# A change to a kernel

A Trainium2 kernel in raw Bass. Each change is traced through the code before it is run; then its result is given, and at the end why.

## The inputs

From the reference program:

~~~python
kernel_name = 'mk_vit_tower_cls_d1_tok_img1024_r4_720e75'
~~~

The reference program's inputs, by name, type and shape:

~~~text
x: float32 [32, 3, 96, 96]
cls_tok: float32 [1, 1, 256]
L0_tok_W: float32 [256, 768]
L0_tok_b: float32 [256]
L0_tok_pos_embd: float32 [1, 36, 256]
L0_attn_Wq: float32 [256, 256]
L0_attn_Wk: float32 [256, 256]
L0_attn_Wv: float32 [256, 256]
L0_attn_Wo: float32 [256, 256]
L0_attn_Wg1: float32 [256, 16]
L0_attn_Wg2: float32 [16, 256]
L0_attn_ln_w: float32 [256]
L0_attn_ln_b: float32 [256]
L0_ffn_gate_weight: float32 [32, 256]
L0_ffn_gate_bias: float32 [32]
L0_ffn_w_gate: float32 [32, 256, 128]
L0_ffn_w_up: float32 [32, 256, 128]
L0_ffn_w_down: float32 [32, 128, 256]
L0_ffn_shared_w_gate: float32 [256, 128]
L0_ffn_shared_w_up: float32 [256, 128]
L0_ffn_shared_w_down: float32 [128, 256]
L0_ffn_anchor_w_gate: float32 [16, 256, 64]
L0_ffn_anchor_w_up: float32 [16, 256, 64]
L0_ffn_anchor_w_down: float32 [16, 64, 256]
~~~

## The kernel

This version passes the check below. Parts that the changes do not touch are left out, as marked.

~~~python
from contextlib import ExitStack
import numpy as np
import concourse.bass as bass
from concourse import mybir
F32 = mybir.dt.float32
I32 = mybir.dt.int32
U32 = mybir.dt.uint32
ALU = mybir.AluOpType
ACT = mybir.ActivationFunctionType
AX = mybir.AxisListType
P = 128
D = 256
KC = D // P
IMAGES, PATCHES = 32, 36
SEQ = PATCHES + 1
TOKENS = IMAGES * SEQ
PC = 3 * 16 * 16 // P
HEADS, HD = 16, 16
TT = 3 * SEQ
TP = 112
TILES = [TT] * (IMAGES // 3) + [IMAGES % 3 * SEQ]
NT = len(TILES)
BLOCKS = [[0, 1], [2, 3], [4, 5], [6, 7], [8, 9], [10]]
NB = len(BLOCKS)
BT = 2 * TT
SIZES = [sum(TILES[t] for t in tiles) for tiles in BLOCKS]
FIRST = [tiles[0] * TT for tiles in BLOCKS]
STRIPS = P // 32
PAIRS = HEADS // 2
EPS = 1e-5
EXPERTS, GROUPS, TOPK = 32, 4, 6
GE = EXPERTS // GROUPS
ANCHORS = 16
LISTS = EXPERTS + ANCHORS
CHOICES = TOPK + 1
RANKED = EXPERTS + 2
TAKEN = 2.0 ** 100
ROUTED_SCALE, ANCHOR_ALPHA = 0.2, 0.1
HIDDEN, ANCHOR_HIDDEN = P, P // 2
UP_COLS, ANCHOR_UP_COLS = KC * 2 * HIDDEN, KC * 2 * ANCHOR_HIDDEN
WX, ANCHOR_WX = UP_COLS + D, ANCHOR_UP_COLS + D
ANCHOR_COLS = ANCHORS * ANCHOR_WX
W_COLS = EXPERTS * WX + ANCHOR_COLS
LIST_ROWS = TOKENS
DUMMY_ROW = LISTS * LIST_ROWS
ROW = D + LISTS + 1
ROUTED_TILES = (TOKENS * TOPK + EXPERTS * (P - 1)) // P
ANCHOR_TILES = (TOKENS + ANCHORS * (P - 1)) // P
XT = ROUTED_TILES + ANCHOR_TILES
CH = 4
FILL_ROW = NT * TP
SUM_ROWS = 11 * P
EARLY_COLS = 19482
PIECES = [(0, 4), (4, 7), (7, 9), (9, 10), (10, NT)]
assert FILL_ROW + P <= SUM_ROWS
LATE_PIECES = 10
BIG = 3.0e38
assert CH == 4 and XT % CH == 0
def build(nc, pt, wt, posr, brow, wqkv, wo, wg1, wg2, lnwb, gwt, gbias, sgu, sd, wx,
          ident_c, cmask_c, turn_c, parity_c, cs_c, before_c, small_c, out):
    with ExitStack() as ctx:
        def sb(name, shape, dt=F32):
            return ctx.enter_context(nc.sbuf_tensor(name, shape, dt))
        def sem(name):
            return ctx.enter_context(nc.semaphore(name))
        W = sb("W", [P, W_COLS])
        taken = [W_COLS - EARLY_COLS]
        late = [taken[0]]
        def early(shape):
            n = int(np.prod(shape))
            v = W[:, taken[0]:taken[0] + n]
            taken[0] += n
            assert taken[0] <= W_COLS
            if len(shape) == 2:
                return v.rearrange("p (a b) -> p a b", b=shape[1])
            if len(shape) == 3:
                return v.rearrange("p (a b c) -> p a b c", b=shape[1], c=shape[2])
            return v
        patches = early([PC * TOKENS])
        w_patch = early([PC, D])
        posb = early([D])[0:TT]
        brow_sb = early([D])[0:TT]
        late.append(taken[0])
        w_qkv = early([KC, 3 * D])
        w_g2 = early([D])[0:HD]
        w_g1 = early([D])[0:HD]
        w_gate = early([KC, D])
        xn = early([2, D])
        xnT = early([KC, BT])
        qk = early([2 * KC, BT])
        rp = early([2 * KC, BT])
        q_two = early([2, KC, BT])
        v_pad = early([2, PAIRS, 3 * HD])
        gate_th = early([KC, BT])
        og = early([KC, BT])
        og_sq = early([KC, BT])
        w_o = early([KC, D])
        w_ow = early([KC, D])
        w_oc = early([KC, D + 1])
        b_wide = early([KC, P])
        bias_o = early([D])
        late.append(W_COLS)
        assert taken[0] == W_COLS, taken[0] - W_COLS
        ln_wb = sb("ln_wb", [P, KC, 2])
        w_route = sb("w_route", [P, KC, EXPERTS])
        bias_rt = sb("bias_rt", [P, EXPERTS])
        w_sgu = sb("w_sgu", [P, KC, D])
        w_sd = sb("w_sd", [P, D])
        ident = sb("ident", [P, P])
        causal = sb("causal", [TT, TT])
        turn = sb("turn", [P, P])
        parity = sb("parity", [P, 2])
        cossin = sb("cossin", [P, 2, SEQ])
        before = sb("before", [P, P])
        ones = sb("ones", [P, P])
        small = sb("small", [P, 3 * LISTS + 16 + 2])
        iota_l, base0, tri4, pcol = (small[:, 0:LISTS], small[:, LISTS:2 * LISTS],
                                     small[:, 2 * LISTS:2 * LISTS + 16], small[:, 2 * LISTS + 16:2 * LISTS + 17])
        w_start = small[:, 2 * LISTS + 17:3 * LISTS + 17]
        h = sb("h", [P, NT, D])
        xrow = sb("xrow", [P, NT, ROW])
        xrow_i = xrow[:, :, :].bitcast(I32)
        x2T = sb("x2T", [P, KC, TOKENS])
        s_gate = sb("s_gate", [P, 2, BT])
        s_hid = sb("s_hid", [P, 2, BT])
        e_sb = sb("e_sb", [P, 2 * HEADS * TT])
        energy = e_sb[:, :].rearrange("p (u h t) -> p u h t", u=2, h=HEADS)
        stats = sb("stats", [P, 2, 6])
        mv = sb("mv", [P, 3, 2, 2])
        nwt = sb("nwt", [P, 4, 3, 2])
        nwt_i = nwt[:, :, :, :].bitcast(I32)
        sig = sb("sig", [P, 2, EXPERTS])
        sc = sb("sc", [P, 2, RANKED])
        swept = sb("swept", [P, 2, RANKED])
        top8 = sb("top8", [P, 2 * GROUPS, 8])
        gs = sb("gs", [P, 3, 2 * GROUPS])
        cmp = sb("cmp", [P, 2, 2, GROUPS, GROUPS])
        tv = sb("tv", [P, 2, 8])
        ti = sb("ti", [P, 2, 8], U32)
        ai = sb("ai", [P, 2], U32)
        unit = sb("unit", [P, 2], U32)
        group_of = sb("group_of", [P, 2])
        chosen = sb("chosen", [P, 2, LISTS])
        base = sb("base", [P, LISTS])
        warm = sb("warm", [P, 1])
        least = sb("least", [P, 2 * GROUPS])
        fifth = sb("fifth", [P, 2])
        magic = sb("magic", [P, 3, 2])
        rnk = sb("rnk", [P, 2, LISTS])
        claimed = sb("claimed", [P, 2, LISTS])
        top_slots = sb("top_slots", [P, 2, 8])
        slot = sb("slot", [P, NT, 8], I32)
        dups = sb("dups", [P, P])
        wsum = sb("wsum", [P, 2, 2])
        cnt_i = sb("cnt_i", [P, LISTS], I32)
        tabf = sb("tabf", [P, 6, LISTS])
        tcol = sb("tcol", [P, 8])
        table = sb("table", [1, 3, P], I32)
        fresh = sb("fresh", [P, P])
        padrow = sb("padrow", [P, ROW])
        padrow_i = padrow[:, :].bitcast(I32)
        at = [0]
        def later(n):
            v = e_sb[:, at[0]:at[0] + n]
            at[0] += n
            assert at[0] <= 2 * HEADS * TT
            return v
        G = later(4 * ROW).rearrange("p (u r) -> p u r", u=4)
        GT = later(2 * D).rearrange("p (u k s) -> p u k s", u=2, k=KC)
        S = later(2 * P).rearrange("p (u s) -> p u s", u=2)
        H = later(2 * P).rearrange("p (u s) -> p u s", u=2)
        UPW = sb("UPW", [P, 2, UP_COLS])
        Y = later(4 * D).rearrange("p (u s) -> p u s", u=4)
        G_i = G.bitcast(I32)
        wcol = sb("wcol", [P, XT])
        tok_of = sb("tok_of", [P, XT], I32)
        tok = sb("tok", [P, CH], I32)
        sums = W[0:TP, 0:CH * NT * D].rearrange("p (c t d) -> p c t d", c=CH, t=NT)
        B = [ctx.enter_context(nc.psum_tensor(f"B{i}", [P, 512], F32)) for i in range(8)]
        rows_d = nc.dram_tensor("rows_d", [DUMMY_ROW + P, ROW], F32).ap()
        sums_d = [nc.dram_tensor(f"sums{c}_d", [SUM_ROWS, D], F32).ap() for c in range(CH)]
# ... lines 182 to 195 left out
        dchain = sem("dchain")
        ini, ini_d = sem("ini"), sem("ini_d")
        scat, scat_anchor, empty = sem("scat"), sem("scat_anchor"), sem("empty")
        cols_ok, table_ps, table_ok = sem("cols_ok"), sem("table_ps"), sem("table_ok")
# ... lines 200 to 202 left out
        added = [sem(f"added{c}") for c in range(CH)]
        meta_ok = sem("meta_ok")
        fin_ld = [(sem(f"fin_ld{q}a"), sem(f"fin_ld{q}b")) for q in range(len(PIECES))]
        fin_ok, fin_pair, out_st = sem("fin_ok"), sem("fin_pair"), sem("out_st")
        block = ctx.enter_context(nc.Block())
        def is_anchor(i, anchor):
            return i < ANCHOR_TILES if isinstance(i, int) else anchor
        def groups(eng, body):
            def straight(lo, hi):
                for i in range(lo, hi):
                    body(i, i, i < ANCHOR_TILES)
            def loop(lo, hi, anchor):
                with eng.Fori(lo // 4, hi // 4) as j:
                    for u in range(4):
                        body(4 * j + u, u + 4, anchor)
            last_anchor = (ANCHOR_TILES - 2) // 4 * 4
            first_routed = -(-(ANCHOR_TILES + 1) // 4) * 4
            straight(0, 4)
            loop(4, last_anchor, True)
            straight(last_anchor, first_routed)
            loop(first_routed, XT - 4, False)
            straight(XT - 4, XT)
        def entry(engine, q, i, top):
            return nc.values_load(table[0:1, q, bass.ds(i, 1)], engines=(engine,), min_val=0, max_val=top,
                                  skip_runtime_bounds_check_because="the table is computed within these bounds")
        def patch_view(b):
            lo = PC * FIRST[b]
            return patches[:, lo:lo + PC * SIZES[b]].rearrange("p (c t) -> p c t", c=PC)
        def load_chunk(eng, c):
            n = SIZES[0]
            eng.dma_start(w_patch[:, c, :], wt[:, c, :]).then_inc(chunk[c], 16)
            eng.dma_start(patches[:, c * n:(c + 1) * n], pt[:, c * n:(c + 1) * n]).then_inc(chunk[c], 16)
        def stage(j):
            return tuple(b if 0 <= b < NB else None for b in (j + 1, j, j - 1, j - 2))
        def within(b, t):
            return t - BLOCKS[b][0], (t - BLOCKS[b][0]) * TT
        @block.sync
        def _(sp):
            for c in range(0, PC, 2):
                load_chunk(sp, c)
            for dst, src in ((posb, posr), (brow_sb, brow)):
                sp.dma_start(dst[:, :], src).then_inc(ld["first"], 16)
            for dst, src in ((w_g1, wg1), (w_g2, wg2)):
                sp.dma_start(dst[:, :], src).then_inc(ld["gates"], 16)
            for dst, src in ((ident, ident_c), (small, small_c)):
                sp.dma_start(dst[:, :], src).then_inc(ld["consts"], 16)
            def load_patches(b):
                lo = PC * FIRST[b]
                sp.dma_start(patches[:, lo:lo + PC * SIZES[b]], pt[:, lo:lo + PC * SIZES[b]]).then_inc(ld[f"patch{b}"], 16)
            load_patches(1)
            sp.dma_start(w_qkv[:, :, :], wqkv).then_inc(ld["consts"], 16)
            for dst, src in ((turn, turn_c), (parity, parity_c)):
                sp.dma_start(dst[:, :], src).then_inc(ld["consts"], 16)
            sp.dma_start(cossin[:, :, :], cs_c).then_inc(ld["consts"], 16)
            for dst, src in ((w_o, wo), (ln_wb, lnwb), (w_route, gwt), (w_sgu, sgu)):
                sp.dma_start(dst[:, :, :], src).then_inc(ld["rest"], 16)
            for dst, src in ((causal, cmask_c), (before, before_c), (bias_rt, gbias), (w_sd, sd)):
                sp.dma_start(dst[:, :], src).then_inc(ld["rest"], 16)
            for b in range(2, NB):
                load_patches(b)
            sp.wait_ge(ini, 5)
            sp.dma_start(rows_d[0:DUMMY_ROW, :].rearrange("(l r) n -> r l n", r=LIST_ROWS)[0:P, :, :],
                         padrow[:, :].unsqueeze(1).to_broadcast([P, LISTS, ROW])).then_inc(empty, 16)
            sp.dma_start(W[:, 0:late[0]], wx[:, 0:late[0]]).then_inc(ld["lists"], 16)
            for c in range(CH):
                sp.dma_start(sums_d[c].rearrange("(a p) n -> p a n", p=P),
                             padrow[:, 0:D].unsqueeze(1).to_broadcast([P, SUM_ROWS // P, D])).then_inc(ini_d, 16)
            sp.dma_start(rows_d[DUMMY_ROW:DUMMY_ROW + P, :], padrow[:, :]).then_inc(ini_d, 16)
            sp.wait_ge(h_emb, NB)
            sp.dma_start(W[:, late[0]:late[1]], wx[:, late[0]:late[1]]).then_inc(ld["late0"], 16)
            sp.wait_ge(h2_ok, NT)
            for p in range(LATE_PIECES):
                width = -(-(late[2] - late[1]) // LATE_PIECES)
                lo = late[1] + p * width
                hi = min(lo + width, late[2])
                sp.dma_start(W[:, lo:hi], wx[:, lo:hi]).then_inc(ld["late1"], 16)
            sp.wait_ge(scat_anchor, 16 * NT)
            sp.wait_ge(ini_d, 16 * (CH + 1))
            sp.wait_ge(table_ok, 1)
            def load_rows(i, u, anchor):
                if isinstance(i, int) and i == ANCHOR_TILES:
                    sp.wait_ge(scat, 16 * NT * TOPK)
                if not isinstance(i, int) or i >= 4:
                    sp.wait_ge(T_ps, i - 3)
                    sp.wait_ge(meta_ok, i - 3)
                else:
                    sp.wait_ge(av_ps, NT)
                row = entry(mybir.EngineType.SP, 1, i, DUMMY_ROW)
                sp.dma_start(G[:, u % 4, :], rows_d[bass.ds(row, P), :]).then_inc(g_ld[u % 4], 16)
            groups(sp, load_rows)
            sp.wait_ge(D_ps, XT)
            for q, (lo, hi) in enumerate(PIECES):
                for c in range(CH):
                    if q == 0:
                        sp.wait_ge(added[c], 16 * (XT // CH))
                    by_partition = sums_d[c][0:FILL_ROW, :].rearrange("(p t) n -> p t n", t=NT)
                    sp.dma_start(sums[:, c, lo:hi, :], by_partition[:, lo:hi, :]).then_inc(fin_ld[q][c // 2], 16)
            out_v = out.rearrange("(p t) n -> p t n", t=NT)
            for q, (lo, hi) in enumerate(PIECES):
                sp.wait_ge(fin_ok, q + 1)
                sp.dma_start(out_v[:, lo:hi, :], h[0:TP, lo:hi, :]).then_inc(out_st, 16)
            sp.wait_ge(out_st, 16 * len(PIECES))
        @block.gpsimd
        def _(pool):
            pool.memset(ones[:, :], 1.0).then_inc(ini, 1)
            pool.memset(padrow[:, 0:ROW - 1], 0.0)
            pool.iota(padrow_i[:, ROW - 1:ROW], pattern=[[0, 1]], base=FILL_ROW, channel_multiplier=1).then_inc(ini, 1)
            pool.memset(xrow[:, :, D + EXPERTS:D + LISTS], ANCHOR_ALPHA)
            pool.iota(xrow_i[:, :, ROW - 1], pattern=[[1, NT]], base=0, channel_multiplier=NT).then_inc(ini, 1)
            pool.memset(h[:, :, :], 0.0).then_inc(ini, 1)
            pool.memset(v_pad[:, :, :, :], 0.0).then_inc(ini, 1)
            pool.wait_ge(ini, 5)
            pool.wait_ge(empty, 16)
            def scatter(t, choices, done):
                n = TILES[t]
                for j in choices:
                    pool.indirect_dma_start(rows_d, bass.IndirectOffsetOnAxis(ap=slot[0:n, t, j:j + 1], axis=0),
                                            xrow[0:n, t, :], None).then_inc(done, 16)
            half = CHOICES // 2 + 1
            for b, tiles in enumerate(BLOCKS[:-1]):
                pool.wait_ge(slot_ok, b + 1)
                for t in tiles:
                    scatter(t, [0], scat_anchor)
                for t in tiles:
                    scatter(t, range(1, half if t == NT - 2 else CHOICES), scat)
            pool.wait_ge(slot_ok, NB)
            scatter(NT - 1, [0], scat_anchor)
            for t in (NT - 2, NT - 1):
                scatter(t, range(half if t == NT - 2 else 1, CHOICES), scat)
            def add_rows(i, u, anchor):
                c = u % CH
                pool.wait_ge(Y_ok, i + 1)
                pool.nop(nofuse=True)
                pool.indirect_dma_start(sums_d[c], bass.IndirectOffsetOnAxis(ap=tok[:, c:c + 1], axis=0),
                                        Y[:, c, :], None, compute_op=ALU.add).then_inc(added[c], 16)
            groups(pool, add_rows)
            for q, (lo, hi) in enumerate(PIECES):
                pool.wait_ge(fin_ld[q][1], 16 * 2)
                pool.tensor_tensor(sums[:, 2, lo:hi, :], sums[:, 2, lo:hi, :], sums[:, 3, lo:hi, :],
                                   ALU.add).then_inc(fin_pair, 1)
        @block.tensor
        def _(pe):
            def embed(b, i, lo=0, hi=PC):
                t, at = BLOCKS[b][i], i * TT
                if b and lo == 0:
                    pe.wait_ge(ld[f"patch{b}"], 16)
                if i == 0 and b and lo == 0:
                    pe.wait_ge(h_emb, b)
                    if b == 2:
                        pe.wait_ge(fold_ok, 1)
                for c in range(lo, hi):
                    if b == 0 and i == 0:
                        pe.wait_ge(chunk[c], 32)
                    m = pe.matmul(B[0][0:TILES[t], i * D:(i + 1) * D], patch_view(b)[:, c, at:at + TILES[t]],
                                  w_patch[:, c, :], start=c == 0, stop=c == PC - 1)
                if i == len(BLOCKS[b]) - 1 and hi == PC:
                    m.then_inc(emb_ps, 1)
            def fold():
                pe.wait_ge(ld["rest"], 16 * 8)
                pe.wait_ge(ini, 5)
                pe.wait_ge(wide_ok, 1)
                pe.wait_ge(h_emb, 2)
                for k in range(KC):
                    pe.matmul(B[0][:, 0:D], ones[:, :], w_ow[:, k, :], start=k == 0, stop=k == KC - 1)
                for k in range(KC):
                    m = pe.matmul(B[3][:, 0:D], b_wide[:, k, :], w_o[:, k, :], start=k == 0, stop=k == KC - 1)
                m.then_inc(fold_ps, 1)
            def normed_transposes(b):
                pe.wait_ge(xn_ok, BLOCKS[b][-1] + 1)
                if b >= 2:
                    pe.wait_ge(x2T_ok, b - 1)
                for t in BLOCKS[b]:
                    i, at = within(b, t)
                    n = TILES[t]
                    for k in range(KC):
                        m = pe.transpose(B[1][:, k * BT + at:k * BT + at + n], xn[0:n, i, k * P:(k + 1) * P], ident[0:n, 0:n])
                m.then_inc(xnT_ps, 1)
            def project_heads(b):
                n = SIZES[b]
                pe.wait_ge(xnT_ok, b + 1)
                for half in range(2):
                    for c in range(KC):
                        lo = half * D + c * P
                        for k in range(KC):
                            m = pe.matmul(B[4 + half][:, c * BT:c * BT + n], w_qkv[:, k, lo:lo + P], xnT[:, k, 0:n],
                                          start=k == 0, stop=k == KC - 1)
                    m.then_inc(qk_ps, 1)
            def project_values(b):
                for t in BLOCKS[b]:
                    i, at = within(b, t)
                    for k in range(KC):
                        m = pe.matmul(B[6][0:TILES[t], i * D:(i + 1) * D], xnT[:, k, at:at + TILES[t]],
                                      w_qkv[:, k, 2 * D:3 * D], start=k == 0, stop=k == KC - 1)
                m.then_inc(v_ps, 1)
            def gate_weights():
                pe.wait_ge(ld["gates"], 16 * 2)
                for k in range(KC):
                    m = pe.matmul(B[2][:, k * D:(k + 1) * D], w_g1[:, k * P:(k + 1) * P], w_g2[:, :], start=True, stop=True)
                m.then_inc(wg_ps, 1)
            def rotate(b):
                n = SIZES[b]
                for half in range(2):
                    pe.wait_ge(qk_ok, 2 * b + half + 1)
                    for c in range(KC):
                        m = pe.matmul(B[4 + half][:, c * BT:c * BT + n], turn[:, :], qk[:, half * KC + c, 0:n],
                                      start=True, stop=True)
                    m.then_inc(rot_ps, 1)
# ... lines 410 to 418 left out
            def energies(b, t):
                (_, at), n = within(b, t), TILES[t]
                pe.wait_ge(qh_ok, b + 1)
                if b >= 1:
                    pe.wait_ge(h2_ok, BLOCKS[b][0])
                for k in range(KC):
                    for r in range(STRIPS):
                        strip = slice(32 * r, 32 * r + 32)
                        if t and k == 0:
                            pe.wait_ge(en_ok, 4 * t - 3 + r)
                        m = pe.matmul(B[4 + r][0:n, 2 * k * n:2 * (k + 1) * n], qk[strip, KC + k, at:at + n],
                                      q_two[strip, :, k, at:at + n], start=True, stop=True)
                        if k == KC - 1:
                            m.then_inc(en_ps, 1)
            def stay_busy(n):
                for _ in range(n):
                    pe.matmul(B[3][:, 0:D], w_patch[:, 0, 0:P], w_patch[:, 0, :], start=True, stop=True)
            def attend(b, t):
                (i, at), n = within(b, t), TILES[t]
                pe.wait_ge(en_ok, 4 * t + 4)
                pe.wait_ge(v_ok, t + 1)
                pe.wait_ge(gate_ok, b + 1)
                for k in range(KC):
                    for odd in range(2):
                        for r in range(STRIPS):
                            v = v_pad[0:n, i, STRIPS * k + r, HD * odd:HD * odd + 2 * HD]
                            m = pe.matmul(B[2][32 * r:32 * r + 32, k * BT + at:k * BT + at + n], v,
                                          energy[0:n, i, 4 * r + 2 * k + odd, 0:n], start=odd == 0, stop=odd == 1,
                                          tile_position=(0, 32 * r))
                m.then_inc(av_ps, 1)
            def out_project(b):
# ... lines 450 to 454 left out
                for t in BLOCKS[b]:
                    (i, at), n = within(b, t), TILES[t]
                    for k in range(KC):
                        pe.matmul(B[3 + 4 * i][0:n, 0:D + 1], og[:, k, at:at + n], w_oc[:, k, :], start=k == 0, stop=k == KC - 1)
                    pe.wait_ge(sq_ok, b + 1)
                    for k in range(KC):
                        m = pe.matmul(B[3 + 4 * i][0:n, D + 1:D + 2], og_sq[:, k, at:at + n], ones[:, 0:1],
                                      start=k == 0, stop=k == KC - 1)
                    m.then_inc(wo_ps, 1)
            def second_transposes(b):
                pe.wait_ge(x2_ok, BLOCKS[b][-1] + 1)
                if b:
                    pe.wait_ge(slot_ok, b)
                for t in BLOCKS[b]:
                    (_, at), n = within(b, t), TILES[t]
                    for k in range(KC):
                        m = pe.transpose(B[1][:, k * BT + at:k * BT + at + n], xrow[0:n, t, k * P:(k + 1) * P], ident[0:n, 0:n])
                m.then_inc(x2T_ps, 1)
            def route(b):
# ... lines 474 to 481 left out
            def rank(b):
# ... lines 483 to 486 left out
                for i, t in enumerate(tiles):
                    n, own = TILES[t], slice(i * LISTS, (i + 1) * LISTS)
                    pe.matmul(bank[0:TT, own], before[0:n, 0:TT], chosen[0:n, i, :], start=True, stop=i == 0)
                    if i:
                        pe.matmul(bank[0:TT, own], ones[0:TT, 0:TT], chosen[0:TT, 0, :], start=False, stop=True)
                for i, t in enumerate(tiles):
                    n = TILES[t]
                    m = pe.matmul(bank[:, 2 * LISTS:3 * LISTS], ones[0:n, :], chosen[0:n, i, :], start=i == 0,
                                  stop=i == len(tiles) - 1)
                m.then_inc(rank_ps, 1)
            def shared_up(b):
                n, r, bank = SIZES[b], FIRST[b], B[4 + b % 2]
                if b < 2:
                    pe.wait_ge(en_ok, 4 * NT)
                else:
                    pe.wait_ge(sh_ok, b - 1)
# ... lines 503 to 507 left out
            def shared_down(b):
# ... lines 509 to 513 left out
                for t in BLOCKS[b]:
                    (i, at), n = within(b, t), TILES[t]
                    m = pe.matmul(B[3 * (b % 2)][0:n, i * D:(i + 1) * D], s_hid[:, b % 2, at:at + n], w_sd[:, :],
                                  start=True, stop=True)
                m.then_inc(sd_ps, 1)
            def table_rows():
                pe.wait_ge(cols_ok, 1)
                for q in range(3):
                    pe.matmul(B[6][0:1, q * P:(q + 1) * P], tcol[:, q:q + 1], ident[:, :], start=True, stop=True)
                pe.matmul(B[6][:, 3 * P:4 * P], ones[:, :], dups[:, :], start=True, stop=True).then_inc(table_ps, 1)
# ... lines 524 to 585 left out
            def turn_rows(i, u):
                pe.wait_ge(g_ld[u % 4], (i - u % 4) * 4 + 16)
                for k in range(KC):
                    m = pe.transpose(B[u % 2][:, k * P:(k + 1) * P], G[:, u % 4, k * P:(k + 1) * P], ident[:, :])
                m.then_inc(T_ps, 1)
            def up(i, u, anchor):
                pe.wait_ge(gt_ok, i + 1)
                pe.wait_ge(upw_ok, i + 1)
                parts = 1 if anchor else 2
                for m in range(parts):
                    for k in range(KC):
                        at = (k * parts + m) * P
                        mm = pe.matmul(B[2 + u % 2][:, m * P:(m + 1) * P], UPW[:, u % 2, at:at + P], GT[:, u % 2, k, :],
                                       start=k == 0, stop=k == KC - 1)
                mm.then_inc(U_ps, 1)
            def down(i, u, anchor):
                size, at = (ANCHOR_WX, ANCHOR_UP_COLS) if anchor else (WX, UP_COLS)
                e = entry(mybir.EngineType.PE, 0, i, (ANCHOR_COLS if anchor else W_COLS) - size)
                if isinstance(i, int) and i == ANCHOR_TILES:
                    pe.wait_ge(ld["late0"], 16)
                    pe.wait_ge(ld["late1"], 16 * LATE_PIECES)
                pe.wait_ge(H_ok, i + 1)
                pe.matmul(B[6 + u % 2][:, 0:D], H[:, u % 2, :], W[:, bass.ds(e, size)][:, at:at + D],
                          start=True, stop=True).then_inc(D_ps, 1)
            def list_tile(i, u, anchor):
                up(i, u, anchor)
                if not isinstance(i, int) or i + 2 < XT:
                    turn_rows(i + 2, u + 2)
                if not isinstance(i, int) or i >= 1:
                    down(i - 1, u - 1, is_anchor(i - 1, anchor))
# ... lines 616 to 620 left out
        def _(act):
            for c in range(1, PC, 2):
                load_chunk(act, c)
            def widen():
                act.wait_ge(ld["rest"], 16 * 8)
                act.wait_ge(ini, 5)
                for k in range(KC):
                    act.activation(w_ow[:, k, :], w_o[:, k, :], ACT.Copy, scale=ln_wb[:, k, 0:1])
                for k in range(KC):
                    m = act.activation(b_wide[:, k, :], ones[:, :], ACT.Copy, scale=ln_wb[:, k, 1:2])
                m.then_inc(wide_ok, 1)
            def fold_bias():
                act.wait_ge(fold_ps, 1)
                act.copy(bias_o[:, :], B[3][:, 0:D]).then_inc(bias_ok, 1)
            def normal(dst, src, t, b, w, done):
                n, i = TILES[t], t - BLOCKS[b][0]
                act.activation(dst, src, ACT.Identity, scale=nwt[0:n, 1, w, i:i + 1], bias=nwt[0:n, 3, w, i:i + 1]).then_inc(done, 1)
            def two_chunks(bank, n):
                return bank[:, 0:KC * BT].rearrange("p (k t) -> p k t", k=KC)[:, :, 0:n]
            def first_norm(b):
                act.wait_ge(ln_ok, b + 1)
                for t in BLOCKS[b]:
                    normal(xn[0:TILES[t], t - BLOCKS[b][0], :], h[0:TILES[t], t, :], t, b, 2, xn_ok)
            def normed_copy(b):
                act.wait_ge(xnT_ps, b + 1)
                act.copy(xnT[:, :, 0:SIZES[b]], two_chunks(B[1], SIZES[b])).then_inc(xnT_ok, 1)
# ... lines 647 to 657 left out
            def gate_tanh(b):
                act.wait_ge(gate_ps, b + 1)
                act.activation(gate_th[:, :, 0:SIZES[b]], two_chunks(B[2], SIZES[b]), ACT.Tanh, scale=0.5).then_inc(gate_ok, 1)
            def split_heads(b):
                act.wait_ge(rope_ok, b + 1)
                for odd in range(2):
                    m = act.activation(q_two[:, odd, :, 0:SIZES[b]], qk[:, 0:KC, 0:SIZES[b]], ACT.Copy,
                                       scale=parity[:, odd:odd + 1])
                m.then_inc(qh_ok, 1)
            def squares(b):
                act.wait_ge(og_ok, b + 1)
                act.activation(og_sq[:, :, 0:SIZES[b]], og[:, :, 0:SIZES[b]], ACT.Square).then_inc(sq_ok, 1)
            def second_norm(b):
                act.wait_ge(ln_ok, b + 3)
                for t in BLOCKS[b]:
                    normal(xrow[0:TILES[t], t, 0:D], h[0:TILES[t], t, :], t, b, 1, x2_ok)
            def second_copy(b):
                act.wait_ge(x2T_ps, b + 1)
                act.copy(x2T[:, :, FIRST[b]:FIRST[b] + SIZES[b]], two_chunks(B[1], SIZES[b])).then_inc(x2T_ok, 1)
            def scores(b):
                act.wait_ge(rt_ps, b + 1)
                for t in BLOCKS[b]:
                    i, n = t - BLOCKS[b][0], TILES[t]
                    m = act.activation(sig[0:n, i, :], B[3][0:n, i * EXPERTS:(i + 1) * EXPERTS], ACT.Sigmoid)
                m.then_inc(rt_ok, 1)
            def shared_silu(b):
                act.wait_ge(su_ps, b + 1)
                if b >= 2:
                    act.wait_ge(sh_ok, b - 1)
                act.activation(s_gate[:, b % 2, 0:SIZES[b]], B[4 + b % 2][:, 0:SIZES[b]], ACT.Silu).then_inc(ss_ok, 1)
            act.wait_ge(ini, 1)
            act.activation(warm[:, :], ones[:, 0:1], ACT.Silu)
            act.wait_ge(wg_ps, 1)
# ... lines 691 to 717 left out
            def list_weights(i, anchor):
                size = ANCHOR_WX if anchor else WX
                top = (ANCHOR_COLS if anchor else W_COLS) - size
                return W[:, bass.ds(entry(mybir.EngineType.Activation, 0, i, top), size)]
            def copy_up(weights, u, anchor):
                n = ANCHOR_UP_COLS if anchor else UP_COLS
                act.copy(UPW[:, u % 2, 0:n], weights[:, 0:n]).then_inc(upw_ok, 1)
# ... lines 725 to 738 left out
            def weigh(i, u):
                act.wait_ge(D_ps, i + 1)
                act.wait_ge(meta_ok, i + 1)
                if not isinstance(i, int) or i >= CH:
                    act.wait_ge(added[u % 4], (i - u % 4) * (16 // CH))
                act.copy(tok[:, u % 4:u % 4 + 1], tok_of[:, bass.ds(i, 1)])
                act.activation(Y[:, u % 4, :], B[6 + u % 2][:, 0:D], ACT.Copy, scale=wcol[:, bass.ds(i, 1)]).then_inc(Y_ok, 1)
            act.wait_ge(ld["lists"], 16)
            act.wait_ge(table_ok, 1)
# ... lines 748 to 752 left out
        def _(dve):
            count = [0]
            def mark(ins):
                count[0] += 1
                ins.then_inc(dchain, 1)
                return count[0]
            def until(n):
                dve.wait_ge(dchain, n)
            def step(ins):
                until(mark(ins))
# ... lines 763 to 771 left out
            def first_guess(w0, w1):
                return mark(dve.scalar_tensor_tensor(nwt_i[:, 1, w0:w1, :], nwt_i[:, 0, w0:w1, :], -0.5, magic[:, w0:w1, :],
                                                     ALU.mult, ALU.add))
            def root_square(w0, w1):
                y = nwt[:, 1, w0:w1, :]
                return mark(dve.scalar_tensor_tensor(nwt[:, 2, w0:w1, :], y, -0.5, y, ALU.mult, ALU.mult))
            def root_times(w0, w1):
                a = nwt[:, 2, w0:w1, :]
                return mark(dve.tensor_tensor(a, a, nwt[:, 0, w0:w1, :], ALU.mult))
            def root_better(w0, w1):
                y = nwt[:, 1, w0:w1, :]
                return mark(dve.scalar_tensor_tensor(y, nwt[:, 2, w0:w1, :], 1.5, y, ALU.add, ALU.mult))
            def inverse_roots(w0, w1):
                until(first_guess(w0, w1))
                for _ in range(3):
                    until(root_square(w0, w1))
                    until(root_times(w0, w1))
                    until(root_better(w0, w1))
            def norms(ahead):
                if ahead is not None:
                    dve.wait_ge(xn_ok, BLOCKS[ahead][-1] + 1)
                step(dve.scalar_tensor_tensor(nwt[:, 0, 1:3, :], mv[:, 1:3, :, 1], EPS,
                                              ones[:, 0:4].rearrange("p (w i) -> p w i", w=2), ALU.add, ALU.mult))
                inverse_roots(1, 3)
                dve.scalar_tensor_tensor(nwt[:, 3, 1:3, :], mv[:, 1:3, :, 0], -1.0, nwt[:, 1, 1:3, :],
                                         ALU.mult, ALU.mult).then_inc(ln_ok, 1)
# ... lines 798 to 824 left out
            def sweep(b):
                k, n = len(BLOCKS[b]), TT
                for u in range(k):
                    dve.match_replace(swept[0:n, u, :], tv[0:n, u, :], sc[0:n, u, :], TAKEN)
                for u in range(k):
                    m = dve.max_index(ti[0:n, u, :], tv[0:n, u, :], sc[0:n, u, :])
                return mark(m)
            def take_experts(b):
                k, n = len(BLOCKS[b]), TT
                dve.scalar_tensor_tensor(chosen[0:n, 0:k, 0:EXPERTS], swept[0:n, 0:k, 0:EXPERTS], TAKEN,
                                         ones[0:n, 0:k * EXPERTS].rearrange("p (k e) -> p k e", k=k), ALU.is_equal, ALU.mult)
                return mark(dve.tensor_tensor(ai[0:n, 0:k], ti[0:n, 0:k, 2], unit[0:n, 0:k], ALU.logical_shift_right))
            def anchor_number(b):
                k, n = len(BLOCKS[b]), TT
                return mark(dve.tensor_copy(group_of[0:n, 0:k], ai[0:n, 0:k]))
            def take_anchors(b):
                k, n = len(BLOCKS[b]), TT
                dve.tensor_tensor(chosen[0:n, 0:k, EXPERTS:LISTS], group_of[0:n, 0:k].unsqueeze(2).to_broadcast([n, k, ANCHORS]),
                                  iota_l[0:n, 0:ANCHORS].unsqueeze(1).to_broadcast([n, k, ANCHORS]),
                                  ALU.is_equal).then_inc(ch_ok, 1)
            def raw_weights(b):
                t0, k, n = BLOCKS[b][0], len(BLOCKS[b]), TT
                dve.wait_ge(ch_ok, b + 1)
                return mark(dve.tensor_tensor(xrow[0:n, t0:t0 + k, D:D + EXPERTS], chosen[0:n, 0:k, 0:EXPERTS],
                                              sig[0:n, 0:k, :], ALU.mult))
            def weight_sums(b):
                t0, k, n = BLOCKS[b][0], len(BLOCKS[b]), TT
                return mark(dve.reduce_sum(wsum[0:n, 0, 0:k], xrow[0:n, t0:t0 + k, D:D + EXPERTS], axis=AX.X))
            def guarded_sums(b):
                k, n = len(BLOCKS[b]), TT
                return mark(dve.scalar_tensor_tensor(wsum[0:n, 0, 0:k], wsum[0:n, 0, 0:k], 1e-20, fifth[0:n, 0:k], ALU.add, ALU.mult))
            def sum_inverse(b):
                k, n = len(BLOCKS[b]), TT
                return mark(dve.reciprocal(wsum[0:n, 1, 0:k], wsum[0:n, 0, 0:k]))
            def weights(b):
                t0, k, n = BLOCKS[b][0], len(BLOCKS[b]), TT
                w = xrow[0:n, t0:t0 + k, D:D + EXPERTS]
                dve.tensor_tensor(w, w, wsum[0:n, 1, 0:k].unsqueeze(2).to_broadcast([n, k, EXPERTS]),
                                  ALU.mult).then_inc(ch_done, 1)
# ... lines 864 to 916 left out
            def place(b):
                k, t0 = len(BLOCKS[b]), BLOCKS[b][0]
                dve.wait_ge(rank_ps, b + 1)
                bank = B[1]
                step(dve.tensor_tensor(rnk[0:TT, 0:k, :], bank[0:TT, 0:k * LISTS].rearrange("p (k l) -> p k l", k=k),
                                       base[0:TT, :].unsqueeze(1).to_broadcast([TT, k, LISTS]), ALU.add))
                dve.tensor_tensor(base[:, :], base[:, :], bank[:, 2 * LISTS:3 * LISTS], ALU.add)
                step(dve.tensor_tensor(claimed[0:TT, 0:k, :], rnk[0:TT, 0:k, :], chosen[0:TT, 0:k, :], ALU.mult))
                for u in range(k):
# ... lines 926 to 931 left out
            def embedded(b):
                dve.wait_ge(emb_ps, b + 1)
                t0, k, n = BLOCKS[b][0], len(BLOCKS[b]), TILES[BLOCKS[b][0]]
                dve.tensor_tensor(h[0:n, t0:t0 + k, :], B[0][0:n, 0:k * D].rearrange("p (k d) -> p k d", k=k),
                                  posb[0:n, :].unsqueeze(1).to_broadcast([n, k, D]), ALU.add).then_inc(h_emb, 1)
                dve.wait_ge(h_emb, b + 1)
                moments(b, 2)
            def add_bias(b):
                t0, k = BLOCKS[b][0], len(BLOCKS[b])
                dve.wait_ge(xn_ok, BLOCKS[b][-1] + 1)
                dve.tensor_tensor(h[0:TT, t0:t0 + k, :], h[0:TT, t0:t0 + k, :],
                                  bias_o[0:TT, :].unsqueeze(1).to_broadcast([TT, k, D]), ALU.add)
            def of_images(ap, b, c):
                return ap.rearrange("p c (i s) -> p c i s", s=SEQ), [P, c, SIZES[b] // SEQ, SEQ]
# ... lines 946 to 960 left out
            def mask_energy(b, t):
                i, n = t - BLOCKS[b][0], TILES[t]
                for r in range(STRIPS):
                    dve.wait_ge(en_ps, 4 * t + r + 1)
                    dve.tensor_tensor(energy[0:n, i, 4 * r:4 * r + 4, 0:n],
                                      B[4 + r][0:n, 0:4 * n].rearrange("p (h t) -> p h t", h=4),
                                      causal[0:n, 0:n].unsqueeze(1).to_broadcast([n, 4, n]),
                                      ALU.mult).then_inc(en_ok, 1)
            def apply_gate(b):
                n = SIZES[b]
                dve.wait_ge(av_ps, BLOCKS[b][-1] + 1)
                dve.wait_ge(gate_ok, b + 1)
                dve.scalar_tensor_tensor(og[:, :, 0:n], gate_th[:, :, 0:n], 1.0,
                                         B[2][:, 0:KC * BT].rearrange("p (c t) -> p c t", c=KC)[:, :, 0:n],
                                         ALU.add, ALU.mult).then_inc(og_ok, 1)
                dve.wait_ge(og_ok, b + 1)
            def row_sums(b):
                for t in BLOCKS[b]:
                    i, n = t - BLOCKS[b][0], TILES[t]
                    dve.wait_ge(wo_ps, t + 1)
                    m = dve.tensor_scalar(mv[0:n, 0, i, :], B[3 + 4 * i][0:n, D:D + 2], 1.0 / D, None, ALU.mult)
                return mark(m)
            def negative_square(b):
                k = len(BLOCKS[b])
                return mark(dve.scalar_tensor_tensor(nwt[:, 2, 0, 0:k], mv[:, 0, 0:k, 0], -1.0, mv[:, 0, 0:k, 0], ALU.mult, ALU.mult))
            def row_variance(b):
                k = len(BLOCKS[b])
                return mark(dve.scalar_tensor_tensor(nwt[:, 0, 0, 0:k], mv[:, 0, 0:k, 1], 4 * EPS, nwt[:, 2, 0, 0:k], ALU.add, ALU.add))
            def add_attention(b):
                for t in BLOCKS[b]:
                    i, n = t - BLOCKS[b][0], TILES[t]
                    dve.scalar_tensor_tensor(h[0:n, t, :], B[3 + 4 * i][0:n, 0:D], nwt[0:n, 1, 0, i:i + 1], h[0:n, t, :],
                                             ALU.mult, ALU.add).then_inc(h2_ok, 1)
                dve.wait_ge(h2_ok, BLOCKS[b][-1] + 1)
                moments(b, 1)
            def attended(b):
                until(row_sums(b))
                until(negative_square(b))
                until(row_variance(b))
                inverse_roots(0, 1)
                add_attention(b)
            def shared_mult(b):
                n = SIZES[b]
                dve.wait_ge(ss_ok, b + 1)
                if b >= 2:
                    dve.wait_ge(sd_ps, b - 1)
                dve.tensor_tensor(s_hid[:, b % 2, 0:n], s_gate[:, b % 2, 0:n], B[4 + b % 2][:, BT:BT + n],
                                  ALU.mult).then_inc(sh_ok, 1)
            def shared_add(b):
                dve.wait_ge(sd_ps, b + 1)
                t0, k, n = BLOCKS[b][0], len(BLOCKS[b]), TILES[BLOCKS[b][0]]
                rows = h[0:n, t0:t0 + k, :]
                dve.tensor_tensor(rows, B[3 * (b % 2)][0:n, 0:k * D].rearrange("p (k d) -> p k d", k=k), rows, ALU.add).then_inc(hs_ok, 1)
            def fold():
                dve.wait_ge(fold_ps, 1)
                for k in range(KC):
                    dve.memset(w_oc[:, k, D:D + 1], 1.0)
                    m = dve.scalar_tensor_tensor(w_oc[:, k, 0:D], B[0][:, 0:D], -1.0 / D, w_ow[:, k, :], ALU.mult, ALU.add)
                m.then_inc(fold_ok, 1)
                dve.wait_ge(bias_ok, 1)
            dve.memset(sc[:, :, EXPERTS:RANKED], BIG)
            dve.memset(mv[:, :, :, :], 1.0)
            step(dve.memset(nwt[:, :, :, :], 1.0))
            dve.memset(chosen[:, :, :], 0.0)
            dve.memset(least[:, :], -BIG)
            dve.memset(unit[:, :], 1)
            dve.memset(magic[:, :, :], float(0x5F3759DF))
            dve.memset(fifth[:, :], 1.0 / ROUTED_SCALE)
            step(dve.memset(sig[:, :, :], 0.5))
            dve.wait_ge(ld["first"], 16 * 2)
            dve.wait_ge(ini, 5)
            step(dve.tensor_tensor(posb[:, :], posb[:, :], brow_sb[:, :], ALU.add))
            for j in range(-1, NB + 1):
                coming, ahead, mid, last = stage(j)
                if j <= 0:
                    embedded(coming)
                    norms(ahead)
                if j == 1:
                    dve.wait_ge(ld["rest"], 16 * 8)
                for t in BLOCKS[mid] if mid is not None else []:
                    mask_energy(mid, t)
                if j == 1:
                    add_bias(mid)
                if coming is not None and j > 1:
                    embedded(coming)
                if mid is not None:
                    apply_gate(mid)
                if last is not None and mid is not None:
                    choose_and_attend(last, mid)
                elif last is not None:
                    choose(last)
                elif mid is not None:
                    attended(mid)
                if last is not None:
                    place(last)
                if j == 1:
                    embedded(coming)
                if j == 0:
                    dve.wait_ge(ld["consts"], 16 * 6)
                    step(dve.tensor_scalar(base[:, :], base0, 1.0, None, ALU.add))
                if ahead is not None:
                    rope(ahead)
                if j == 0:
                    fold()
                if j > 0:
                    norms(ahead)
                if ahead is not None and j > 0:
                    add_bias(ahead)
            choose(NB - 1)
            place(NB - 1)
            counts, tiles_of, ends, starts, mine, t5 = (tabf[:, q, :] for q in range(6))
            list_c, row_c, weight_c, start_c, over_c, base_c, used_c, dup_c = (tcol[:, q:q + 1] for q in range(8))
            step(dve.scalar_tensor_tensor(counts, base[:, :], -1.0, base0, ALU.add, ALU.subtract))
            step(dve.tensor_scalar(cnt_i[:, :], counts, float(P - 1), None, ALU.add))
            step(dve.tensor_scalar(cnt_i[:, :], cnt_i[:, :], 7, None, ALU.logical_shift_right))
            step(dve.tensor_copy(tiles_of, cnt_i[:, :]))
            dve.tensor_tensor_scan(ends[:, 0:EXPERTS], ones[:, 0:EXPERTS], tiles_of[:, 0:EXPERTS],
                                   float(ANCHOR_TILES), ALU.mult, ALU.add)
            step(dve.tensor_tensor_scan(ends[:, EXPERTS:LISTS], ones[:, 0:ANCHORS], tiles_of[:, EXPERTS:LISTS],
                                        0.0, ALU.mult, ALU.add))
            step(dve.tensor_tensor(starts, ends, tiles_of, ALU.subtract))
            shared_mult(0)
            dve.tensor_scalar(mine, starts, pcol, None, ALU.is_le)
            step(dve.tensor_scalar(t5, ends, pcol, None, ALU.is_gt))
            step(dve.tensor_tensor(mine, mine, t5, ALU.mult))
            step(dve.tensor_scalar(counts, counts, -float(P), 0.0, ALU.add, ALU.max))
            dve.reduce_sum(used_c, mine, axis=AX.X)
            for col, of_list in ((start_c, starts), (over_c, counts), (base_c, base0), (weight_c, iota_l), (list_c, w_start)):
                step(dve.tensor_tensor(t5, mine, of_list, ALU.mult))
                step(dve.reduce_sum(col, t5, axis=AX.X))
            step(dve.tensor_tensor(dup_c, pcol, start_c, ALU.subtract))
            step(dve.tensor_scalar(dup_c, dup_c, float(P), None, ALU.mult))
            step(dve.tensor_tensor(row_c, dup_c, over_c, ALU.min))
            step(dve.tensor_tensor(dup_c, dup_c, row_c, ALU.subtract))
            step(dve.tensor_tensor(row_c, row_c, base_c, ALU.add))
            step(dve.tensor_scalar(used_c, used_c, -float(DUMMY_ROW), float(DUMMY_ROW), ALU.mult, ALU.add))
            dve.tensor_tensor(row_c, row_c, used_c, ALU.add)
            dve.tensor_scalar(dups[:, :], ident[:, :], dup_c, None, ALU.mult)
            dve.tensor_scalar(weight_c, weight_c, float(D), None, ALU.add).then_inc(cols_ok, 1)
            shared_mult(1)
            shared_add(0)
            dve.wait_ge(table_ps, 1)
            dve.tensor_copy(table[:, :, :].rearrange("p a b -> p (a b)"), B[6][0:1, 0:3 * P])
            dve.tensor_scalar(fresh[:, :], B[6][:, 3 * P:4 * P], pcol, None, ALU.is_le).then_inc(table_ok, 1)
            dve.wait_ge(table_ok, 1)
            for b in range(2, NB):
                shared_mult(b)
                shared_add(b - 1)
            shared_add(NB - 1)
            def take_rows(i, v):
                dyn = not isinstance(i, int)
                dve.wait_ge(T_ps, i + 1)
                if dyn or i >= 2:
                    dve.wait_ge(U_ps, i - 1)
                dve.tensor_copy(GT[:, v % 2, :, :].rearrange("p k s -> p (k s)"), B[v % 2][:, 0:D]).then_inc(gt_ok, 1)
                at = entry(mybir.EngineType.DVE, 2, i, ROW - 1)
                dve.tensor_tensor(wcol[:, bass.ds(i, 1)], G[:, v % 4, bass.ds(at, 1)], fresh[:, bass.ds(i, 1)], ALU.mult)
                dve.tensor_copy(tok_of[:, bass.ds(i, 1)], G_i[:, v % 4, ROW - 1:ROW]).then_inc(meta_ok, 1)
            def hidden(i, u, anchor):
                dve.wait_ge(silu_ok, i + 1)
                if anchor:
                    if isinstance(i, int) and i < 2:
                        dve.memset(H[ANCHOR_HIDDEN:P, u % 2, :], 0.0)
                    n = ANCHOR_HIDDEN
                    ups = B[2 + u % 2][n:2 * n, 0:P]
                else:
                    n = HIDDEN
                    ups = B[2 + u % 2][:, P:2 * P]
                dve.tensor_tensor(H[0:n, u % 2, :], S[0:n, u % 2, :], ups, ALU.mult).then_inc(H_ok, 1)
                if not isinstance(i, int) or i + 2 < XT:
                    take_rows(i + 2, u + 2)
            take_rows(0, 0)
            take_rows(1, 1)
            groups(dve, hidden)
            def add_sums(q, c):
                lo, hi = PIECES[q]
                return dve.tensor_tensor(h[0:TP, lo:hi, :], h[0:TP, lo:hi, :], sums[:, c, lo:hi, :], ALU.add)
            for q in range(len(PIECES)):
                dve.wait_ge(fin_ld[q][0], 16 * 2)
                step(add_sums(q, 0))
                step(add_sums(q, 1))
                dve.wait_ge(fin_pair, q + 1)
                add_sums(q, 2).then_inc(fin_ok, 1)
def host_layout(a):
    f = {k: np.asarray(v) for k, v in a.items()}
    def chunks(m):
        return m.reshape(-1, P, m.shape[-1]).transpose(1, 0, 2)
    x = f["x"].reshape(IMAGES, 3, 6, 16, 6, 16).transpose(1, 3, 5, 0, 2, 4).reshape(PC * P, IMAGES, PATCHES)
    patches = np.zeros((PC * P, IMAGES, SEQ), x.dtype)
    patches[:, :, 1:] = x
    pos = np.concatenate([f["cls_tok"][0], f["L0_tok_pos_embd"][0]], 0)
    bias = np.zeros((SEQ, D), pos.dtype)
    bias[1:] = f["L0_tok_b"]
    wq, wk, wv = f["L0_attn_Wq"], f["L0_attn_Wk"], f["L0_attn_Wv"]
    def lists(gate, up, down):
        n, _, hidden = gate.shape
        both = np.stack([m.reshape(n, KC, P, hidden).transpose(2, 0, 1, 3) for m in (gate, up)], 3)
        w = np.zeros((P, n, 2 * KC * hidden + D), gate.dtype)
        w[:, :, 0:2 * KC * hidden] = both.reshape(P, n, 2 * KC * hidden)
        w[0:hidden, :, 2 * KC * hidden:] = down.transpose(1, 0, 2)
        return w.reshape(P, -1)
    wx = np.concatenate([lists(f["L0_ffn_anchor_w_gate"], f["L0_ffn_anchor_w_up"], f["L0_ffn_anchor_w_down"]),
                         lists(f["L0_ffn_w_gate"], f["L0_ffn_w_up"], f["L0_ffn_w_down"])], 1)
    by_chunk = chunks(patches.reshape(PC * P, TOKENS))
    return dict(
        pt=np.concatenate([by_chunk[:, :, lo:lo + n].reshape(P, -1) for lo, n in zip(FIRST, SIZES)], 1), wt=chunks(f["L0_tok_W"].T),
        posr=np.tile(pos, (3, 1)), brow=np.tile(bias, (3, 1)),
        wqkv=chunks(np.concatenate([wq, wk, wv], 1)), wo=chunks(f["L0_attn_Wo"]), wg1=f["L0_attn_Wg1"].T,
        wg2=f["L0_attn_Wg2"], lnwb=chunks(np.stack([f["L0_attn_ln_w"], f["L0_attn_ln_b"]], 1)),
        gwt=chunks(f["L0_ffn_gate_weight"].T), gbias=np.tile(f["L0_ffn_gate_bias"], (P, 1)),
        sgu=chunks(np.concatenate([f["L0_ffn_shared_w_gate"], f["L0_ffn_shared_w_up"]], 1)),
        sd=f["L0_ffn_shared_w_down"], wx=wx)
def constants():
    tok = np.arange(TT)
    img, pos = tok // SEQ, tok % SEQ
    causal = ((img[:, None] == img[None]) & (pos[None] >= pos[:, None])).astype(np.float32)
    inv = (1.0 / np.float32(10000.0) ** (np.arange(0, HD, 2, dtype=np.float32) / np.float32(HD))).astype(np.float32)
    ang = np.arange(SEQ).astype(np.float32)[:, None] * inv[None]
    cos, sin = np.cos(ang).T, np.sin(ang).T
    cs = np.stack([np.concatenate([cos, cos], 0), np.concatenate([-sin, sin], 0)], 1)
    cs = np.tile(cs, (P // HD, 1, 1))
    row = np.arange(P)
    turn = (row[:, None] == (row[None] ^ (HD // 2))).astype(np.float32)
    parity = (row[:, None] // HD % 2 == np.arange(2)[None]).astype(np.float32)
    before = np.triu(np.ones((P, P), np.float32), 1)
    small = np.zeros((P, 3 * LISTS + 16 + 2), np.float32)
    small[:, 0:LISTS] = np.arange(LISTS)
    small[:, LISTS:2 * LISTS] = np.arange(LISTS) * LIST_ROWS
    small[:, 2 * LISTS:2 * LISTS + 16] = np.tril(np.ones((GROUPS, GROUPS)), -1).ravel()
    small[:, 2 * LISTS + 16] = np.arange(P)
    small[:, 2 * LISTS + 17:3 * LISTS + 17] = [ANCHOR_COLS + e * WX if e < EXPERTS else (e - EXPERTS) * ANCHOR_WX
                                               for e in range(LISTS)]
    return dict(ident_c=np.eye(P, dtype=np.float32), cmask_c=causal, turn_c=turn, parity_c=parity, cs_c=cs.astype(np.float32),
                before_c=before, small_c=small)
def kernel(**inputs):
    import concourse.bacc as bacc
    from concourse.bass_utils import run_bass_kernel_spmd
    nc = bacc.Bacc("TRN2", target_bir_lowering=False, num_devices=1)
    arrays, args = {}, {}
    for name, a in {**host_layout(inputs), **constants()}.items():
        a = np.ascontiguousarray(a)
        arrays[f"in_{name}"] = a
        args[name] = nc.dram_tensor(f"in_{name}", a.shape, mybir.dt.from_np(a.dtype), kind="ExternalInput").ap()
    out = nc.dram_tensor("out_h", (FILL_ROW, D), F32, kind="ExternalOutput").ap()
    build(nc, **args, out=out)
    r = run_bass_kernel_spmd(nc, [arrays], core_ids=[0])
    rows = r.results[0]["out_h"].reshape(TP, NT, D)[:TT].transpose(1, 0, 2).reshape(NT * TT, D)
    return rows[:TOKENS].reshape(IMAGES, SEQ, D)
~~~

## The check

Each version is built for the chip and then run in the instruction-level simulator with its race detector on. The run must end, and the outputs must be finite and agree with the reference within bounds. A version can fail by a data race, a semaphore race, a deadlock, NaN or inf, wrong values, a read of memory that it has not written, or a refusal by the build. The simulator fills memory that was never written with NaN and refuses most reads of bytes that still belong to an earlier tile.

## Change 1, to the kernel above

~~~diff
--- before.py
+++ after.py
@@ -43,7 +43,8 @@
 W_COLS = EXPERTS * WX + ANCHOR_COLS
 LIST_ROWS = TOKENS
 DUMMY_ROW = LISTS * LIST_ROWS
-ROW = D + LISTS + 1
+ROW = 5 * 64
+TOKEN = D + LISTS
 ROUTED_TILES = (TOKENS * TOPK + EXPERTS * (P - 1)) // P
 ANCHOR_TILES = (TOKENS + ANCHORS * (P - 1)) // P
 XT = ROUTED_TILES + ANCHOR_TILES
@@ -305,10 +306,12 @@
         @block.gpsimd
         def _(pool):
             pool.memset(ones[:, :], 1.0).then_inc(ini, 1)
-            pool.memset(padrow[:, 0:ROW - 1], 0.0)
-            pool.iota(padrow_i[:, ROW - 1:ROW], pattern=[[0, 1]], base=FILL_ROW, channel_multiplier=1).then_inc(ini, 1)
+            pool.memset(padrow[:, 0:TOKEN], 0.0)
+            pool.memset(padrow[:, TOKEN + 1:ROW], 0.0)
+            pool.iota(padrow_i[:, TOKEN:TOKEN + 1], pattern=[[0, 1]], base=FILL_ROW, channel_multiplier=1).then_inc(ini, 1)
             pool.memset(xrow[:, :, D + EXPERTS:D + LISTS], ANCHOR_ALPHA)
-            pool.iota(xrow_i[:, :, ROW - 1], pattern=[[1, NT]], base=0, channel_multiplier=NT).then_inc(ini, 1)
+            pool.memset(xrow[:, :, TOKEN + 1:ROW], 0.0)
+            pool.iota(xrow_i[:, :, TOKEN], pattern=[[1, NT]], base=0, channel_multiplier=NT).then_inc(ini, 1)
             pool.memset(h[:, :, :], 0.0).then_inc(ini, 1)
             pool.memset(v_pad[:, :, :, :], 0.0).then_inc(ini, 1)
             pool.wait_ge(ini, 5)
@@ -1113,9 +1116,9 @@
                 if dyn or i >= 2:
                     dve.wait_ge(U_ps, i - 1)
                 dve.tensor_copy(GT[:, v % 2, :, :].rearrange("p k s -> p (k s)"), B[v % 2][:, 0:D]).then_inc(gt_ok, 1)
-                at = entry(mybir.EngineType.DVE, 2, i, ROW - 1)
+                at = entry(mybir.EngineType.DVE, 2, i, TOKEN)
                 dve.tensor_tensor(wcol[:, bass.ds(i, 1)], G[:, v % 4, bass.ds(at, 1)], fresh[:, bass.ds(i, 1)], ALU.mult)
-                dve.tensor_copy(tok_of[:, bass.ds(i, 1)], G_i[:, v % 4, ROW - 1:ROW]).then_inc(meta_ok, 1)
+                dve.tensor_copy(tok_of[:, bass.ds(i, 1)], G_i[:, v % 4, TOKEN:TOKEN + 1]).then_inc(meta_ok, 1)
             def hidden(i, u, anchor):
                 dve.wait_ge(silu_ok, i + 1)
                 if anchor:
~~~

### Trace

1. The hunks, in order.
   - Constants: `ROW` goes from 256 + 48 + 1 = 305 to 320, and the new `TOKEN` is 304. Shapes touched without an edited line are `xrow` [P, 11, ROW], `padrow` [P, ROW], `G` (4 * ROW columns of `e_sb`), the offsets of `GT`, `S`, `H` and `Y` behind it, and `rows_d`.
   - Pool prologue: `padrow` is filled by memset 0:304, memset 305:320 and iota 304:305. `xrow` gains memset 305:320, and its iota targets column 304. Semaphore `ini` is involved.
   - `take_rows`: the bound of `at` becomes `TOKEN`, and the token is read from column 304 of `G_i`.

2. Does `e_sb` still hold the later views? Its width is 2 * 16 * 111 = 3552 columns. `G` takes 4 * 320 = 1280 and `GT` 512 (1792). `S` and `H` take 256 each (2304), and `Y` takes 1024 (3328). `UPW` is its own tensor. The check `assert at[0] <= 2 * HEADS * TT` holds with 224 columns left.

3. Does the SBUF total fit? `W_COLS` = 32 * 768 + 16 * 512 = 32768. The large printed tensors beside it, in columns, are `h` 2816, `xrow` 3520, `x2T` 2368, `s_gate` and `s_hid` 888, `e_sb` 3552, `UPW` 1024, `w_sgu` 512, `table` 384 and `padrow` 320. That makes 15384.
   The small ones (constants, routing buffers, `tabf`, `wcol` and `tok_of` with XT = 87 + 25 = 112, and so on) add about 2944. The sum is about 51096 columns, or 204384 bytes. The Trainium skill's SBUF page puts usable space near 208 KiB, which is 212992 bytes. About 8.4 KiB is left, and the change itself adds 660 + 60 bytes. Rounding some fifty tensors up by at most 31 bytes each takes under 2 KiB. No overflow follows.

4. Is every column of `padrow` written before it is read? Memset covers 0:304, memset covers 305:320, and iota covers 304. The union is 0:320 and no two overlap. The first readers are sp's DMAs, after `sp.wait_ge(ini, 5)`.
   The `ini` increments are `ones`, the padrow iota, the xrow iota, `h` and `v_pad`, still exactly five. The new padrow memset carries no increment, but it stands ahead of the iota that does.

5. Could that uncounted memset still be running when `ini` reaches 5? The GPSIMD page warns that consecutive Pool instructions are no barrier between cores. It also says each core does its share of N before N+1, and that an instruction completes only when all eight cores are done. So the completion of the following iota covers every core's share of the memset before it. No Pool instruction here reads another core's partitions. The suspicion closes.

6. The same for `xrow`. Memset 288:304, memset 305:320 and iota 304 are disjoint. ACT writes `xrow[0:TILES[t], t, 0:D]`, which is 0:256, and DVE `raw_weights` writes 256:288. Neither touches 305:320, so the extra Pool write meets no other writer. The reader `scatter` sends `xrow[0:n, t, :]` after `pool.wait_ge(ini, 5)` and `slot_ok`. All 320 columns are written: 0:256 by the norm, 256:288 by the weights, 288:304, 304, and 305:320.

7. Are the memset operands legal? `xrow[:, :, TOKEN + 1:ROW]` is [128, 11, 15] with inner step 1 and outer step 320, in SBUF on GpSimd, fp32. `padrow[:, TOKEN + 1:ROW]` is [128, 15]. The iota destination `xrow_i[:, :, TOKEN]` is [128, 11], the same shape as before. The `xrow` and `padrow` bitcasts keep element size 4, so column 304 names the same word in both views.

8. `rows_d` is [56832 + 128, 320]. Who writes each column before `load_rows`?
   - The `empty` fill writes rows 0 to 127 of each of the 48 lists with `to_broadcast([P, LISTS, ROW])`, 320 wide.
   - Its destination comes from `rows_d[0:DUMMY_ROW, :]`, whose last dimension is also 320.
   - The dummy rows come from `padrow[:, :]`, 320 wide.
   - Scatters write whole rows of 320.

   No tail column of a row stays unwritten. The fill gives 8 * 48 runs per engine, far below 65,535.

9. Do scatter and fill stay ordered? `pool.wait_ge(empty, 16)` is untouched. sp waits `scat_anchor` at 16 * 11, `ini_d` at 16 * 5 and `table_ok`. At tile 25 it waits `scat` at 16 * 11 * 6 = 1056. The scatter count is unchanged: six blocks, eleven tiles, choice 0 plus choices 1 to 6. For t = 9, choices 1 to 3 come in the loop and 4 to 6 after it.

10. Do the row numbers still address correctly? Slots and `row_c` count rows, with `base0` = list * 1184, and none depends on ROW. The highest row used as a start is 56832, and 56832 + 128 rows is exactly the tensor. The element offset there is 56832 * 320 = 18186240, above 2^24. Could that round? If the product were formed in fp32, a multiple of 64 below 2^30 is exact, so the larger row stride loses nothing. The lines of `place` that form the slots are partly left out, but the row unit they must produce is fixed by `base0`.

11. The loops. At trip 0, `G[:, 0, :]` takes columns 0:1280 / 4, which is 0:320 of `e_sb`, after `sp.wait_ge(av_ps, NT)`. At trip 3 it takes 960:1280. At trip 4 slot 0 is reused after `T_ps` >= 1 and `meta_ok` >= 1. Trip 60 waits for 57, and trip 111 for 108. `T_ps` covers PE's reads of 0:256, and `meta_ok` covers DVE's reads of the weight and token columns. Nothing reads 305:320 of `G`, so no new release is owed.

12. Could the shifted views now meet `energy`? `GT` moves from 1220 to 1280, and `Y` ends at 3328 instead of 3268. All energy reads end with `av_ps` = 11, which the first G load awaits. `GT` follows `T_ps`, which follows a G load. `S` and `H` come behind `U_ps` in the chain. `Y` is written after `D_ps`. Every view therefore lies behind the same event, wherever it falls in `e_sb`. The move adds no early writer.

13. Initialised bytes in the shifted `H`: `hidden` writes partitions 0:64, and for i < 2 memsets 64:128 of both slots. `Y` and `GT` are written on all 128 partitions. The shift leaves no unwritten cells in what `down` reads.

14. `take_rows`: `at` comes from `weight_c` + D, with list numbers 0 to 47, so 256 to 303. An unused table column gives 256. The bound 304 is below 320, so `bass.ds(at, 1)` stays inside the slot. Column 304 is where both iotas put the token number. Padding rows carry FILL_ROW + p = 1232 + p, at most 1359 < SUM_ROWS = 1408. Keeping `ROW - 1` would have read the zero padding, but all three places use `TOKEN`.

15. PSUM banks, matmul shapes and other semaphores are not touched. The left-out lines could only matter by naming `ROW - 1`. The diff shows no edit there, and nothing printed suggests such a use.

16. Weighing: no fault was found. The riskiest new access is the DMA of the padding columns 305:320 from `padrow` and `xrow`. It is closed by the two new memsets ahead of the iotas that raise `ini`, and by the waits for `ini` >= 5. The space sums also close. The forecast is a pass.

Verdict before the run: it passes the check (chance of passing: 93 in 100).

### Result

The version passed the check. It also gave the right result on a Trainium2 chip.

## Why change 1 passed

A near version failed with a data race:

~~~text
RaceCondition: Single-core race (core 0)
WRITE(padrow) without proper synchronization with prior op WRITE(padrow) which is Pool instruction #6, but this WRITE is only synchronized with Pool instructions through #4.
Prior Instruction I-459 :  PL Memset out=[dt.float32@padrow_set:[[320, 128], [1, 320]]] mode=Const constant=0 
Current Instruction I-460 :  PL Iota out=[dt.int32@padrow_set+304:[[320, 128], [1, 1]]] pattern=[[0, 1]] base=1232 channel_multiplier=1  update:S[ini]++1
~~~

From that version to this one:

~~~diff
--- before.py
+++ after.py
@@ -307,5 +307,6 @@
         def _(pool):
             pool.memset(ones[:, :], 1.0).then_inc(ini, 1)
-            pool.memset(padrow[:, :], 0.0)
+            pool.memset(padrow[:, 0:TOKEN], 0.0)
+            pool.memset(padrow[:, TOKEN + 1:ROW], 0.0)
             pool.iota(padrow_i[:, TOKEN:TOKEN + 1], pattern=[[0, 1]], base=FILL_ROW, channel_multiplier=1).then_inc(ini, 1)
             pool.memset(xrow[:, :, D + EXPERTS:D + LISTS], ANCHOR_ALPHA)
@@ -1116,5 +1117,5 @@
                     dve.wait_ge(U_ps, i - 1)
                 dve.tensor_copy(GT[:, v % 2, :, :].rearrange("p k s -> p (k s)"), B[v % 2][:, 0:D]).then_inc(gt_ok, 1)
-                at = entry(mybir.EngineType.DVE, 2, i, TOKEN - 1)
+                at = entry(mybir.EngineType.DVE, 2, i, TOKEN)
                 dve.tensor_tensor(wcol[:, bass.ds(i, 1)], G[:, v % 4, bass.ds(at, 1)], fresh[:, bass.ds(i, 1)], ALU.mult)
                 dve.tensor_copy(tok_of[:, bass.ds(i, 1)], G_i[:, v % 4, TOKEN:TOKEN + 1]).then_inc(meta_ok, 1)
~~~

The widened row leaves fifteen new padding columns, which need a fill, and the token number now sits inside the row at column 304. The easiest break is a fill that also covers that column. This version writes `padrow[:, 0:TOKEN]` and `padrow[:, TOKEN + 1:ROW]`, which are columns 0:304 and 305:320, and the iota writes only 304. The three writes share no byte, so the Pool instructions need no wait between them. The two `xrow` memsets beside its iota are disjoint from it in the same way.

The near version had `pool.memset(padrow[:, :], 0.0)`. Its message shows the memset over `[1, 320]` and the iota at `padrow_set+304`, with the Iota synchronized with Pool only through #4 while the Memset is #6. Issue order on Pool did not satisfy the detector for two writes of the same bytes. That rule comes from the message. The kernel before the change kept to it with `padrow[:, 0:ROW - 1]`.

The other hunk moves a bound from 303 to 304. `at` needs 256 to 303, so both bounds hold and the message does not concern it. No chip run of the near version is shown. Both writes start at partition 0 and cover 128 partitions, so each core likely rewrites only its own share in order.

The trace in hindsight. The forecast was right. Step 4 decided it with "The union is 0:320 and no two overlap", and step 6 did the same for `xrow`. Neither step said that an overlap between two Pool writes would itself fail, and the last step credits the fill's coverage and `ini` >= 5 instead. The recounts agree: 51096 columns, 204384 bytes, 3328 of 3552 columns in `e_sb`, and 1359 below 1408. Steps 10, 12 and 15 lean in part on left-out lines (parts of `place`, the ACT lines that write `S`, and any use of `ROW - 1`). The pass settles for the simulator, and the chip result supports, that no such line broke the new row width. It also settles the doubt in step 5 about the memset without an increment.

To carry over. When a change moves a field into the interior of a row and pads behind it, check that the Pool fills leave out exactly the column that a later Pool instruction writes with no wait between, and that together the writes still cover the whole row.
